# Decoder-layer kernel: spacing of the normalisation steps in the static plan, order of the expert matmul stages, and a shorter start-up of constants

A Trainium2 kernel in raw Bass, reviewed for correctness before it was run.

## The reference

~~~python
import numpy as np
import jax
import jax.numpy as jnp
def _softmax(x, axis=-1):
    return jax.nn.softmax(x, axis=axis)
def _gelu(x):
    return jax.nn.gelu(x, approximate=True)
def _silu(x):
    return jax.nn.silu(x)
def _sigmoid(x):
    return jax.nn.sigmoid(x)
def _layernorm(x, axis=-1, eps=1e-05):
    m = jnp.mean(x, axis=axis, keepdims=True)
    v = jnp.var(x, axis=axis, keepdims=True)
    return (x - m) / jnp.sqrt(v + eps)
def _scatter_add(tgt, idx, src, axis=0):
    return tgt.at[idx].add(src)
def _segment_sum(src, seg, n):
    return jax.ops.segment_sum(src, seg, n)
kernel_name = 'mk_decoder_preln_d1_seqx_r8_2b5d64'
def setup_inputs(seed: int=0):
    np.random.seed(seed)
    _w = jnp.asarray
    def _rec_inputs():
        import jax
        import jax.numpy as jnp
        _rk = jax.random.key(seed)
        x = -0.0003929 + 0.9999 * jax.random.normal(jax.random.fold_in(_rk, 1), (16, 128, 128), jnp.float32)
        _lenS = 128 - jax.random.randint(jax.random.fold_in(_rk, 7), (16,), 0, max(1, 128 // 4) + 1, jnp.int32)
        _lenS2 = 77 - jax.random.randint(jax.random.fold_in(_rk, 8), (16,), 0, max(1, 77 // 4) + 1, jnp.int32)
        _ctx_768P = jax.random.normal(jax.random.fold_in(_rk, 11), (16, 16, 96), jnp.float32)
        _ctx_768c = jax.random.dirichlet(jax.random.fold_in(_rk, 511), 0.3 * jnp.ones((16,), jnp.float32), (16, 77))
        _ctx_768t = jnp.einsum('bsk,bkd->bsd', _ctx_768c, _ctx_768P)
        _ctx_768t = _ctx_768t * jax.lax.rsqrt(jnp.mean(jnp.square(_ctx_768t)) + 1e-12) * 0.953939
        ctx_768 = 0.00095986 + 0.999812 * (_ctx_768t + 0.3 * jax.random.normal(jax.random.fold_in(_rk, 611), (16, 77, 96), jnp.float32))
        _validS = jnp.arange(128)[None, :] < _lenS[:, None]
        _validS2 = jnp.arange(77)[None, :] < _lenS2[:, None]
        _causal = jnp.tril(jnp.ones((128, 128), dtype=bool))
        mask_BxS2_bf1 = jnp.ones((16, 77), dtype=bool)
        return (x, ctx_768, mask_BxS2_bf1)
    x, ctx_768, mask_BxS2_bf1 = _rec_inputs()
    def _L0_attn_setup():
        import jax, jax.numpy as jnp
        import numpy as np
        def _wkv_scan(key, value, time_decay, time_first):
            w = -jnp.exp(time_decay)
            B, T, C = key.shape
            def step(carry, kv):
                num, den, mx = carry
                k, v = kv
                mo = jnp.maximum(mx, k + time_first)
                e1 = jnp.exp(mx - mo)
                e2 = jnp.exp(k + time_first - mo)
                out = (e1 * num + e2 * v) / (e1 * den + e2)
                ms = jnp.maximum(mx + w, k)
                e1s = jnp.exp(mx + w - ms)
                e2s = jnp.exp(k - ms)
                return ((e1s * num + e2s * v, e1s * den + e2s, ms), out)
            init = (jnp.zeros((B, C), key.dtype), jnp.zeros((B, C), key.dtype), jnp.full((B, C), -1e+38, key.dtype))
            kT = jnp.swapaxes(key, 0, 1)
            vT = jnp.swapaxes(value, 0, 1)
            _, outs = jax.lax.scan(step, init, (kT, vT))
            return jnp.swapaxes(outs, 0, 1)
        key = jax.random.key(seed)
        ks = jax.random.split(key, 10)
        B, T, C = (8, 256, 128)
        s = 1.0 / np.sqrt(C)
        return {'x': jax.random.normal(ks[0], (B, T, C), jnp.float32), 'wk': jax.random.normal(ks[1], (C, C), jnp.float32) * s, 'wv': jax.random.normal(ks[2], (C, C), jnp.float32) * s, 'wr': jax.random.normal(ks[3], (C, C), jnp.float32) * s, 'wo': jax.random.normal(ks[4], (C, C), jnp.float32) * s, 'time_decay': jax.random.normal(ks[5], (C,), jnp.float32) * 0.5, 'time_first': jax.random.normal(ks[6], (C,), jnp.float32) * 0.5, 'mix_k': jax.random.uniform(ks[7], (1, 1, C), jnp.float32), 'mix_v': jax.random.uniform(ks[8], (1, 1, C), jnp.float32), 'mix_r': jax.random.uniform(ks[9], (1, 1, C), jnp.float32)}
    _L0_attn_all = _L0_attn_setup()
    _L0_attn_in = {k: v for k, v in _L0_attn_all.items() if k in ('wk', 'wv', 'wr', 'wo', 'time_decay', 'time_first', 'mix_k', 'mix_v', 'mix_r')}
    del _L0_attn_all
    def _L0_xattn_setup():
        import jax, jax.numpy as jnp
        import numpy as np
        DIM = 128
        CTX_DIM = 96
        HEADS = 16
        key = jax.random.key(seed)
        ks = jax.random.split(key, 7)
        B, N, M = (4, 512, 32)
        x = jax.random.normal(ks[0], (B, N, DIM), dtype=jnp.float32)
        context = jax.random.normal(ks[1], (B, M, CTX_DIM), dtype=jnp.float32)
        context_mask = jnp.ones((B, M), dtype=bool)
        s_d = 1.0 / np.sqrt(DIM)
        s_c = 1.0 / np.sqrt(CTX_DIM)
        Wq = jax.random.normal(ks[2], (DIM, DIM), dtype=jnp.float32) * s_d
        Wk = jax.random.normal(ks[3], (CTX_DIM, DIM), dtype=jnp.float32) * s_c
        Wv = jax.random.normal(ks[4], (CTX_DIM, DIM), dtype=jnp.float32) * s_c
        Wo = jax.random.normal(ks[5], (DIM, DIM), dtype=jnp.float32) * s_d
        return {'x': x, 'context': context, 'context_mask': context_mask, 'Wq': Wq, 'Wk': Wk, 'Wv': Wv, 'Wo': Wo}
    _L0_xattn_all = _L0_xattn_setup()
    _L0_xattn_in = {k: v for k, v in _L0_xattn_all.items() if k in ('Wq', 'Wk', 'Wv', 'Wo')}
    del _L0_xattn_all
    def _L0_ffn_setup():
        import jax, jax.numpy as jnp
        import numpy as np
        ALPHA = 1.5
        TEMP = 1.0
        N_ITER = 25
        THRESH = 1e-09
        def entmax_bisect(X, alpha=ALPHA, n_iter=N_ITER):
            d = X.shape[-1]
            inv_am1 = 1.0 / (alpha - 1.0)
            Xs = X * (alpha - 1.0)
            max_val = jnp.max(Xs, axis=-1, keepdims=True)
            tau_lo = max_val - 1.0
            tau_hi = max_val - (1.0 / d) ** (alpha - 1.0)
            f_lo = jnp.sum(jnp.maximum(Xs - tau_lo, 0.0) ** inv_am1, axis=-1, keepdims=True) - 1.0
            def body(i, carry):
                tau_lo, dm, _ = carry
                dm = dm * 0.5
                tau_m = tau_lo + dm
                f_m = jnp.sum(jnp.maximum(Xs - tau_m, 0.0) ** inv_am1, axis=-1, keepdims=True) - 1.0
                tau_lo = jnp.where(f_m * f_lo >= 0.0, tau_m, tau_lo)
                return (tau_lo, dm, tau_m)
            dm0 = tau_hi - tau_lo
            _, _, tau_m = jax.lax.fori_loop(0, n_iter, body, (tau_lo, dm0, tau_lo))
            p = jnp.maximum(Xs - tau_m, 0.0) ** inv_am1
            return p / jnp.sum(p, axis=-1, keepdims=True)
        key = jax.random.key(seed)
        ks = jax.random.split(key, 8)
        B, S, D, E = (2, 128, 128, 8)
        F = 4 * D
        return {'x': jax.random.normal(ks[0], (B, S, D), jnp.float32), 'Wr': jax.random.normal(ks[1], (D, E), jnp.float32) * 0.02, 'br': jnp.zeros((E,), jnp.float32), 'W1': jax.random.normal(ks[2], (E, D, F), jnp.float32) * 0.02, 'b1': jnp.zeros((E, F), jnp.float32), 'W2': jax.random.normal(ks[3], (E, F, D), jnp.float32) * 0.02, 'b2': jnp.zeros((E, D), jnp.float32)}
    _L0_ffn_all = _L0_ffn_setup()
    _L0_ffn_in = {k: v for k, v in _L0_ffn_all.items() if k in ('Wr', 'br', 'W1', 'b1', 'W2', 'b2')}
    del _L0_ffn_all
    return {'x': x, 'ctx_768': ctx_768, 'mask_BxS2_bf1': mask_BxS2_bf1, 'L0_attn_wk': _L0_attn_in['wk'], 'L0_attn_wv': _L0_attn_in['wv'], 'L0_attn_wr': _L0_attn_in['wr'], 'L0_attn_wo': _L0_attn_in['wo'], 'L0_attn_time_decay': _L0_attn_in['time_decay'], 'L0_attn_time_first': _L0_attn_in['time_first'], 'L0_attn_mix_k': _L0_attn_in['mix_k'], 'L0_attn_mix_v': _L0_attn_in['mix_v'], 'L0_attn_mix_r': _L0_attn_in['mix_r'], 'L0_xattn_Wq': _L0_xattn_in['Wq'], 'L0_xattn_Wk': _L0_xattn_in['Wk'], 'L0_xattn_Wv': _L0_xattn_in['Wv'], 'L0_xattn_Wo': _L0_xattn_in['Wo'], 'L0_ffn_Wr': _L0_ffn_in['Wr'], 'L0_ffn_br': _L0_ffn_in['br'], 'L0_ffn_W1': _L0_ffn_in['W1'], 'L0_ffn_b1': _L0_ffn_in['b1'], 'L0_ffn_W2': _L0_ffn_in['W2'], 'L0_ffn_b2': _L0_ffn_in['b2']}
def reference(x, ctx_768, mask_BxS2_bf1, L0_attn_wk, L0_attn_wv, L0_attn_wr, L0_attn_wo, L0_attn_time_decay, L0_attn_time_first, L0_attn_mix_k, L0_attn_mix_v, L0_attn_mix_r, L0_xattn_Wq, L0_xattn_Wk, L0_xattn_Wv, L0_xattn_Wo, L0_ffn_Wr, L0_ffn_br, L0_ffn_W1, L0_ffn_b1, L0_ffn_W2, L0_ffn_b2):
    import jax
    import jax.numpy as jnp
    def _L0_attn_ref(x, wk, wv, wr, wo, time_decay, time_first, mix_k, mix_v, mix_r):
        import jax, jax.numpy as jnp
        import numpy as np
        def _wkv_scan(key, value, time_decay, time_first):
            w = -jnp.exp(time_decay)
            B, T, C = key.shape
            def step(carry, kv):
                num, den, mx = carry
                k, v = kv
                mo = jnp.maximum(mx, k + time_first)
                e1 = jnp.exp(mx - mo)
                e2 = jnp.exp(k + time_first - mo)
                out = (e1 * num + e2 * v) / (e1 * den + e2)
                ms = jnp.maximum(mx + w, k)
                e1s = jnp.exp(mx + w - ms)
                e2s = jnp.exp(k - ms)
                return ((e1s * num + e2s * v, e1s * den + e2s, ms), out)
            init = (jnp.zeros((B, C), key.dtype), jnp.zeros((B, C), key.dtype), jnp.full((B, C), -1e+38, key.dtype))
            kT = jnp.swapaxes(key, 0, 1)
            vT = jnp.swapaxes(value, 0, 1)
            _, outs = jax.lax.scan(step, init, (kT, vT))
            return jnp.swapaxes(outs, 0, 1)
        prev_x = jnp.pad(x, ((0, 0), (1, 0), (0, 0)))[:, :-1, :]
        k_in = x * mix_k + prev_x * (1.0 - mix_k)
        v_in = x * mix_v + prev_x * (1.0 - mix_v)
        r_in = x * mix_r + prev_x * (1.0 - mix_r)
        key = jnp.einsum('btc,dc->btd', k_in, wk)
        value = jnp.einsum('btc,dc->btd', v_in, wv)
        receptance = jax.nn.sigmoid(jnp.einsum('btc,dc->btd', r_in, wr))
        wkv = _wkv_scan(key, value, time_decay, time_first)
        rwkv = receptance * wkv
        return jnp.einsum('btc,dc->btd', rwkv, wo)
    def _L0_xattn_ref(x, context, context_mask, Wq, Wk, Wv, Wo):
        import jax, jax.numpy as jnp
        import numpy as np
        DIM = 128
        CTX_DIM = 96
        HEADS = 16
        B, N, _ = x.shape
        M = context.shape[1]
        hd = DIM // HEADS
        scale = hd ** (-0.5)
        q = (x @ Wq).reshape(B, N, HEADS, hd).transpose(0, 2, 1, 3)
        k = (context @ Wk).reshape(B, M, HEADS, hd).transpose(0, 2, 1, 3)
        v = (context @ Wv).reshape(B, M, HEADS, hd).transpose(0, 2, 1, 3)
        scores = jnp.einsum('bhid,bhjd->bhij', q, k) * scale
        max_neg = -jnp.finfo(scores.dtype).max
        scores = jnp.where(context_mask[:, None, None, :], scores, max_neg)
        attn = jax.nn.softmax(scores, axis=-1)
        out = jnp.einsum('bhij,bhjd->bhid', attn, v)
        out = out.transpose(0, 2, 1, 3).reshape(B, N, DIM)
        return out @ Wo
    def _L0_ffn_ref(x, Wr, br, W1, b1, W2, b2):
        import jax, jax.numpy as jnp
        import numpy as np
        ALPHA = 1.5
        TEMP = 1.0
        N_ITER = 25
        THRESH = 1e-09
        def entmax_bisect(X, alpha=ALPHA, n_iter=N_ITER):
            d = X.shape[-1]
            inv_am1 = 1.0 / (alpha - 1.0)
            Xs = X * (alpha - 1.0)
            max_val = jnp.max(Xs, axis=-1, keepdims=True)
            tau_lo = max_val - 1.0
            tau_hi = max_val - (1.0 / d) ** (alpha - 1.0)
            f_lo = jnp.sum(jnp.maximum(Xs - tau_lo, 0.0) ** inv_am1, axis=-1, keepdims=True) - 1.0
            def body(i, carry):
                tau_lo, dm, _ = carry
                dm = dm * 0.5
                tau_m = tau_lo + dm
                f_m = jnp.sum(jnp.maximum(Xs - tau_m, 0.0) ** inv_am1, axis=-1, keepdims=True) - 1.0
                tau_lo = jnp.where(f_m * f_lo >= 0.0, tau_m, tau_lo)
                return (tau_lo, dm, tau_m)
            dm0 = tau_hi - tau_lo
            _, _, tau_m = jax.lax.fori_loop(0, n_iter, body, (tau_lo, dm0, tau_lo))
            p = jnp.maximum(Xs - tau_m, 0.0) ** inv_am1
            return p / jnp.sum(p, axis=-1, keepdims=True)
        B, S, D = x.shape
        xt = x.reshape(B * S, D)
        logits = (xt @ Wr + br) / TEMP
        gates = entmax_bisect(logits)
        gates = jnp.where(gates > THRESH, gates, 0.0)
        h = jax.nn.relu(jnp.einsum('td,edf->etf', xt, W1) + b1[:, None, :])
        y = jnp.einsum('etf,efd->etd', h, W2) + b2[:, None, :]
        out = jnp.einsum('etd,te->td', y, gates)
        return out.reshape(B, S, D)
    x = x + _L0_attn_ref(_layernorm(x, axis=-1), L0_attn_wk, L0_attn_wv, L0_attn_wr, L0_attn_wo, L0_attn_time_decay, L0_attn_time_first, L0_attn_mix_k, L0_attn_mix_v, L0_attn_mix_r)
    x = x + _L0_xattn_ref(_layernorm(x, axis=-1), ctx_768, mask_BxS2_bf1, L0_xattn_Wq, L0_xattn_Wk, L0_xattn_Wv, L0_xattn_Wo)
    x = x + _L0_ffn_ref(_layernorm(x, axis=-1), L0_ffn_Wr, L0_ffn_br, L0_ffn_W1, L0_ffn_b1, L0_ffn_W2, L0_ffn_b2)
    return x
_drawn_inputs = setup_inputs
def setup_inputs(seed=0):
    import zlib
    import numpy as np
    out = dict(_drawn_inputs(seed))
    spreads = {'L0_ffn_br': (0.0, 0.51), 'L0_ffn_b1': (0.0, 0.757), 'L0_ffn_b2': (0.0, 0.1)}
    factors = {}
    for name, (base, spread) in spreads.items():
        noise = np.random.default_rng([zlib.crc32(name.encode()), seed]).standard_normal(out[name].shape)
        drawn = base * np.exp(spread * noise) if base else spread * noise
        out[name] = jnp.asarray(drawn.astype(out[name].dtype))
    for name, factor in factors.items():
        out[name] = (out[name] * factor).astype(out[name].dtype)
    return out
~~~

## The kernel before

This version passed the check below.

Parts that the change does not touch are left out, as marked.

~~~python
from contextlib import ExitStack
import concourse.bass as bass
from concourse import mybir
F32 = mybir.dt.float32
F32R = mybir.dt.float32r
BF16 = mybir.dt.bfloat16
U8 = mybir.dt.uint8
ALU = mybir.AluOpType
ACT = mybir.ActivationFunctionType
AX_X = mybir.AxisListType.X
P = 128
B, T, C = 16, 128, 128
SIZES = (4, 4, 4, 4)
G = len(SIZES)
START = [sum(SIZES[:g]) for g in range(G)]
GB = max(SIZES)
N = GB * T
TP = T + 1
NPAD = GB * TP
M, CTX = 77, 96
H, HD = 16, 8
QH = 4
NQ = H // QH
SQ = QH * M
KT = -(-SQ // P)
SP = KT * P
E, F = 8, 512
FT = F // P
NS = E * FT
NEWTON = 6
PROBS = 4
EPS = 1e-5
THRESH = 1e-9
NEG = -1e38
MASKED = 3.3895313892515355e38
PACK = {}
_at = 0
for _name, _n in (("ident", P), ("qmask", QH), ("vmask", KT * H), ("cols", 5), ("wkT", C), ("wvT", C),
                  ("wrT", C), ("woT", C), ("Wq", C), ("Wo", C), ("Wr", E), ("b1", NS), ("b2", E)):
    PACK[_name] = (_at, _at + _n)
    _at += _n
PACKED = _at
def mixing_steps(g, t):
    return {
        0: [("stats", 0, g, None)],
        1: [("norm", 0, g, None), ("turn", 0, g, None)],
        3: [("key", g)],
        4: [("value", g)],
        5: [("receptance", g), ("maximum", g)],
        6: [("exponents", g)],
        9: [("scans", g)],
        12: [("mix", g)],
        13: [("inverse", g)],
        14: [("rwkv", g)],
        16: [("mixed", g)],
        18: [("stats", 1, g, None)],
        20: [("norm", 1, g, None), ("turn", 1, g, None)],
        22: [("query", g)],
    }.get(t, [])
MIXING_TICKS = 23
def attention_steps(g, t):
    out = []
    units = NQ * SIZES[g]
    if 0 <= t - 5 < units:
        out.append(("probs_v", g, t - 5))
    if t % NQ == 0 and t < units:
        out.append(("context", g, t // NQ))
    if 0 <= t - 1 < units:
        out.append(("scores", g, t - 1))
    if 0 <= t - 3 < units:
        out.append(("turn_probs", g, t - 3))
    for after, what in ((10, [("turn_heads", g)]), (12, [("attended", g), ("stats", 2, g)]),
                        (14, [("norm", 2, g), ("turn", 2, g)])):
        b, rest = divmod(t - after, NQ)
        if rest == 0 and 0 <= b < SIZES[g]:
            out += [(*w, b) for w in what]
    if t == units + 12:
        out.append(("router", g))
    if 0 <= t - units - 13 <= NEWTON:
        out.append(("threshold", g, t - units - 13))
    return out
DOWN_LAG, GATE_LAG = 2, 8
EXPERT_TICKS = NS + GATE_LAG - FT + 1
def expert_steps(g, t):
    out = []
    if t < NS:
        out.append(("hidden", g, t))
    if 0 <= t - DOWN_LAG < NS:
        out.append(("down", g, t - DOWN_LAG))
    e, rest = divmod(t - GATE_LAG, FT)
    if rest == 0 and 0 <= e < E:
        out.append(("gated", g, e))
    if t == EXPERT_TICKS - 1:
        out.append(("store", g))
    return out
def plan():
    mixing_at, attention_at, experts_at = {0: 0}, {0: MIXING_TICKS}, {}
    mixing_at[1] = MIXING_TICKS
    at = MIXING_TICKS + NQ * SIZES[0] + 13
    for g in range(G):
        experts_at[g] = at
        attention_at[g + 1], mixing_at[g + 2] = at, at
        at += NS
    steps = []
    for t in range(at + EXPERT_TICKS - NS):
        for g in range(G):
            if 0 <= t - experts_at[g] < EXPERT_TICKS:
                steps += expert_steps(g, t - experts_at[g])
        for g in range(G):
            if t >= attention_at[g]:
                steps += attention_steps(g, t - attention_at[g])
        for g in range(G):
            if t >= mixing_at[g]:
                steps += mixing_steps(g, t - mixing_at[g])
    return steps
def build(nc, x, ctxT, mask, pack, wkv96, br, w1, w2, out):
    steps = plan()
    nth = {}
    seen = {}
    for st in steps:
        seen[st[0]] = seen.get(st[0], 0) + 1
        nth[st] = seen[st[0]]
    SHARED = ("turn", "key", "value", "receptance", "mixed", "query", "context", "probs_v",
              "turn_heads", "attended", "router", "gated")
    shared = {st: i for i, st in enumerate(s for s in steps if s[0] in SHARED)}
    with ExitStack() as ctx:
        def sb(name, shape, dt=F32):
            return ctx.enter_context(nc.sbuf_tensor(name, shape, dt))
        def ps(name):
            return ctx.enter_context(nc.psum_tensor(name, [P, 512], F32))
        def sem(name):
            return ctx.enter_context(nc.semaphore(name))
        resid = sb("resid", [P, B, C])
        pk = sb("pk", [P, PACKED])
# ... lines 135 to 139 left out
        w1_lo = sb("w1_lo", [P, E * F], F32R)
        w2_sb = sb("w2_sb", [P, NS * C])
        mask_u8 = sb("mask_u8", [P, B * M], U8)
        mask_bias = sb("mask_bias", [P, B, M], BF16)
        ones_b = sb("ones_b", [P, P], BF16)
        ones_f = sb("ones_f", [1, P])
        half_neg = sb("half_neg", [P, GB])
        mix_c = sb("mix_c", [P, 3])
        w_now = sb("w_now", [P, 3, C])
        w_before = sb("w_before", [P, 3, C])
        decay_w = sb("decay_w", [P, 1])
        decay_row = sb("decay_row", [P, NPAD])
        bn = sb("bn", [P, B, 6])
        mv = sb("mv", [P, 3, B, 2])
        var_e = sb("var_e", [P, 3, B])
        rstd = sb("rstd", [P, 3, B])
        xn = sb("xn", [P, B, C])
        xT1 = sb("xT1", [P, 2, NPAD])
        xT2 = sb("xT2", [P, N])
        xT3 = sb("xT3", [P, N])
        x_hi = sb("x_hi", [P, 2, N], F32R)
        x_lo = sb("x_lo", [P, 2, N], F32R)
        k_sb = sb("k_sb", [P, NPAD])
        v_sb = sb("v_sb", [P, NPAD])
        er = sb("er", [P, N])
        mx = sb("mx", [P, NPAD])
        ex = sb("ex", [P, 4, NPAD])
        ev = sb("ev", [P, NPAD])
        num = sb("num", [P, NPAD])
        den = sb("den", [P, NPAD])
# ... lines 170 to 173 left out
        qT = sb("qT", [P, 2, N])
        ctx4 = sb("ctx4", [CTX, 2, SP])
        kbd = sb("kbd", [P, 3, SQ])
        vbd = sb("vbd", [P, 3, KT * H * (HD + 1)])
        smax = sb("smax", [P, 2, QH])
        prob = sb("prob", [P, PROBS, SP])
        probT = sb("probT", [P, 3, SP])
        rsum = sb("rsum", [P, 2, QH])
        heads = sb("heads", [P, 2, C])
# ... lines 183 to 198 left out
        x_in = [sem(f"x_in{g}") for g in range(G)]
        pack_in, ctx_in, small_in = sem("pack_in"), sem("ctx_in"), sem("small_in")
        w1_in, w2_in = [sem(f"w1_in{e}") for e in range(E)], sem("w2_in")
        w1_split = sem("w1_split")
        pool_step = sem("pool_step")
        pool_const, dve_const, act_const = sem("pool_const"), sem("dve_const"), sem("act_const")
        dve_step = sem("dve_step")
        stats_ready, rstd_ready, normed = sem("stats_ready"), sem("rstd_ready"), sem("normed")
        full = [sem("full0"), sem("full1")]
# ... lines 208 to 220 left out
        stored = sem("stored")
        def part(name):
            return pk[:, PACK[name][0]:PACK[name][1]]
        ident = part("ident")
        cols = part("cols")
        first = cols[:, 1:2]
        def now(t):
            return t.rearrange("p (b t) -> p b t", t=TP)[:, :, 1:TP]
        def before(t):
            return t.rearrange("p (b t) -> p b t", t=TP)[:, :, 0:T]
        def pads(t):
            return t.rearrange("p (b t) -> p b t", t=TP)[:, :, 0:1]
        def by_batch(t):
# ... lines 234 to 251 left out
        def wait_down(eng, i):
            if i % FT == FT - 1:
                eng.wait_ge(y_full, i // FT + 1)
            else:
                eng.wait_ge(hid_used, i // FT * (FT - 1) + i % FT + 1)
        def batches(g, b):
            return range(START[g], START[g] + SIZES[g]) if b is None else range(START[g] + b, START[g] + b + 1)
        def group_of(i):
            g = max(g for g in range(G) if START[g] <= i)
            return g, i - START[g]
        def unit(n):
            g, b = group_of(n // NQ)
            return g, NQ * b + n % NQ
        block = ctx.enter_context(nc.Block())
        @block.sync
        def _(sp):
            sp.dma_start(resid[:, 0:SIZES[0], :], x[:, 0:SIZES[0], :]).then_inc(x_in[0], 16)
            sp.dma_start(pk[:, :], pack).then_inc(pack_in, 16)
            sp.dma_start(w96[:, :], wkv96).then_inc(ctx_in, 16)
            sp.dma_start(ctx_sb[:, :, :], ctxT).then_inc(ctx_in, 16)
            sp.dma_start(br_sb[:, :], br).then_inc(small_in, 16)
            for q in range(NQ):
                sp.dma_start(mask_u8[32 * q:32 * q + 1, :], mask).then_inc(small_in, 16)
            for g in range(1, G):
                at = slice(START[g], START[g] + SIZES[g])
                sp.dma_start(resid[:, at, :], x[:, at, :]).then_inc(x_in[g], 16)
            for e in range(E):
                if e >= 2:
                    sp.wait_ge(w1_split, e - 1)
                sp.dma_start(w1_raw[:, e % 2, :], w1[:, e * F:(e + 1) * F]).then_inc(w1_in[e], 16)
                if e == 1:
                    sp.dma_start(w2_sb[:, :], w2).then_inc(w2_in, 16)
            for g in range(G):
                wait_moved(sp, ("gated", g, E - 1))
                at = slice(START[g], START[g] + SIZES[g])
                sp.dma_start(out[:, at, :], resid[:, at, :]).then_inc(stored, 16)
            sp.wait_ge(stored, 16 * G)
        @block.gpsimd
        def _(pool):
            chain = [0]
            def link(ins):
                chain[0] += 1
                ins.then_inc(pool_step, 1)
                pool.wait_ge(pool_step, chain[0])
            nc.gpsimd.memset(half_neg[:, :], -0.5)
            nc.gpsimd.memset(xT1[:, :, :], 0.0)
            nc.gpsimd.memset(ex[:, :, :], 0.0)
            nc.gpsimd.memset(v_sb[:, :], 0.0)
            nc.gpsimd.memset(ev[:, :], 0.0)
            nc.gpsimd.memset(k_sb[:, :], NEG)
            nc.gpsimd.memset(prob[:, :, :], 0.0)
            nc.gpsimd.memset(ctx4[:, :, :], 0.0)
            nc.gpsimd.memset(ones_b[:, :], 1.0)
            link(nc.gpsimd.memset(ones_f[:, :], 1.0))
            nc.gpsimd.memset(var_e[:, :, :], 1.0).then_inc(pool_const, 1)
            def split_w1(e):
                pool.wait_ge(w1_in[e], 16)
                hi, raw = w1_hi[:, e * F:(e + 1) * F], w1_raw[:, e % 2, :]
                link(nc.gpsimd.tensor_copy(hi, raw))
                nc.gpsimd.tensor_tensor(w1_lo[:, e * F:(e + 1) * F], raw, hi.bitcast(F32), ALU.subtract)\
                    .then_inc(w1_split, 1)
            def stats(st):
                _, k, g, b = st
                pool.wait_ge(stats_ready, nth[st])
                at = batches(g, b)
                lo, hi = at[0], at[-1] + 1
                v = var_e[:, k, lo:hi]
                link(nc.gpsimd.tensor_scalar(v, mv[:, k, lo:hi, 1], EPS, 1.0, ALU.add, ALU.mult))
                nc.gpsimd.tensor_tensor(rstd[:, k, lo:hi], v, half_neg[:, 0:hi - lo], ALU.pow)\
                    .then_inc(rstd_ready, 1)
            def replicate(i):
                if i == 0:
                    pool.wait_ge(ctx_in, 32)
                if i >= 2:
                    wait_full(pool, ("context", *group_of(i - 2)))
                nc.gpsimd.tensor_copy(ctx4[:, i % 2, 0:SQ].rearrange("p (h m) -> p h m", m=M),
                                      ctx_sb[:, i:i + 1, :].broadcast_to([CTX, QH, M]))\
                    .then_inc(ctx4_ready, 1)
            early = 0
            for st in steps:
                if st[0] == "stats":
                    stats(st)
                if st[0] == "stats" and st[1] == 0 and st[2] == 0:
                    replicate(0)
                    replicate(1)
                if st[0] == "context" and START[st[1]] + st[2] + 2 < B:
                    replicate(START[st[1]] + st[2] + 2)
                if st[0] in ("key", "scores") and early < E:
                    split_w1(early)
                    early += 1
        @block.scalar
        def _(act):
            act.wait_ge(pack_in, 16)
            nc.scalar.activation(decay_w[:, :], cols[:, 0:1], ACT.Exp).then_inc(act_const, 1)
            act.wait_ge(pool_const, 1)
            def turn(st):
                _, k, g, b = st
                wait_full(act, st)
                src = shared_bank(st)
                if k == 0:
                    if g >= 2:
                        wait_full(act, ("receptance", g - 2))
                    moved(nc.scalar.activation(now(xT1[:, g % 2, 0:npad(g)]), by_batch(src[:, 0:tok(g)]), ACT.Copy),
                          st)
                elif k == 1:
                    if g >= 1:
                        wait_full(act, ("query", g - 1))
                    moved(nc.scalar.activation(xT2[:, 0:tok(g)], src[:, 0:tok(g)], ACT.Copy), st)
                else:
# ... lines 361 to 363 left out
                    if g >= 2:
                        act.wait_ge(z_full, NS * (g - 1))
                    nc.scalar.activation(x_hi[:, g % 2, at], src[:, 0:T], ACT.Copy).then_inc(hi_ready, 1)
                    moved(nc.scalar.activation(xT3[:, at], src[:, 0:T], ACT.Copy), st)
            def key(st):
                g = st[1]
                wait_full(act, st)
                if g >= 1:
                    act.wait_ge(mixing_read, g)
                moved(nc.scalar.activation(now(k_sb[:, 0:npad(g)]), by_batch(shared_bank(st)[:, 0:tok(g)]), ACT.Copy), st)
            def value(st):
                g = st[1]
                wait_full(act, st)
                moved(nc.scalar.activation(now(v_sb[:, 0:npad(g)]), by_batch(shared_bank(st)[:, 0:tok(g)]), ACT.Copy), st)
            def receptance(st):
                wait_full(act, st)
                n = tok(st[1])
                moved(nc.scalar.activation(er[:, 0:n], shared_bank(st)[:, 0:n], ACT.Exp, scale=-1.0), st)
            def exponents(st):
                g = st[1]
                for i in range(2):
                    act.wait_ge(exponents_ready, 2 * g + i + 1)
                    part2 = ex[:, 2 * i:2 * i + 2, 0:npad(g)].rearrange("p e (b t) -> p e b t", t=TP)[:, :, :, 1:TP]
                    nc.scalar.activation(part2, part2, ACT.Exp).then_inc(exps_ready, 1)
            def query(st):
                g = st[1]
                wait_full(act, st)
# ... lines 391 to 394 left out
            def scores(st):
                u = nth[st] - 1
                act.wait_ge(scores_read, u + 1)
                pr = prob[:, u % PROBS, 0:SQ]
                nc.scalar.activation(pr, pr, ACT.Exp).then_inc(exp_ready, 1)
            def turn_probs(st):
                u = nth[st] - 1
                act.wait_ge(probs_turned, u + 1)
                if u >= 3:
                    wait_full(act, ("probs_v", *unit(u - 3)))
                nc.scalar.activation(probT[:, u % 3, :], bank_p[:, 0:SP], ACT.Copy).then_inc(probT_ready, 1)
            def turn_heads(st):
                i = nth[st] - 1
                wait_full(act, st)
                if i >= 2:
                    wait_full(act, ("attended", *group_of(i - 2)))
                moved(nc.scalar.activation(headsT[:, i % 2, :], shared_bank(st)[:, 0:C], ACT.Copy), st)
            def router(st):
                g = st[1]
                wait_full(act, st)
                if g >= 1:
                    act.wait_ge(gates_ready, g)
                n = SIZES[g]
                moved(nc.scalar.activation(xs[:, 0:n, :], shared_bank(st)[:, 0:n * E]
                                           .rearrange("p (b e) -> p b e", e=E), ACT.Copy, scale=0.5), st)
            def hidden(st):
                i, s, n = nth[st] - 1, st[2], tok(st[1])
                act.wait_ge(z_full, i + 1)
                if i >= 4:
                    wait_down(act, i - 4)
                nc.scalar.activation(hid[:, i % 4, 0:n], bank_z[i % 2][:, 0:n], ACT.Relu,
                                     bias=part("b1")[:, s:s + 1]).then_inc(hid_ready, 1)
            def down(st):
                _, g, s = st
                if s % FT < FT - 1:
                    return
                e = s // FT
                i = E * g + e
                act.wait_ge(y_full, i + 1)
                if i >= 2:
                    wait_full(act, ("gated", (i - 2) // E, (i - 2) % E))
                n = tok(g)
                nc.scalar.activation(yT[:, i % 2, 0:n], bank_y[:, 0:n], ACT.Identity,
                                     bias=part("b2")[:, e:e + 1]).then_inc(y_ready, 1)
            run = {"turn": turn, "key": key, "value": value, "receptance": receptance, "exponents": exponents,
                   "query": query, "scores": scores, "turn_probs": turn_probs, "turn_heads": turn_heads,
                   "router": router, "hidden": hidden, "down": down}
            for st in steps:
                if st[0] in run:
                    run[st[0]](st)
        @block.vector
        def _(dve):
            chain = [0]
            def link(ins):
                chain[0] += 1
                ins.then_inc(dve_step, 1)
                dve.wait_ge(dve_step, chain[0])
            v = nc.vector
            v.memset(decay_row[:, :], 0.0).then_inc(dve_step, 1)
            chain[0] += 1
            dve.wait_ge(pack_in, 16)
            dve.wait_ge(pool_const, 1)
            link(v.tensor_scalar(mix_c[:, :], cols[:, 2:5], -1.0, 1.0, ALU.mult, ALU.add))
            for i, name in enumerate(("wkT", "wvT", "wrT")):
                v.tensor_scalar(w_now[:, i, :], part(name), cols[:, 2 + i:3 + i], None, ALU.mult)
                ins = v.tensor_scalar(w_before[:, i, :], part(name), mix_c[:, i:i + 1], None, ALU.mult)
            ins.then_inc(dve_const, 1)
            dve.wait_ge(act_const, 1)
            v.tensor_scalar(now(decay_row[:, :]), now(decay_row[:, :]), decay_w[:, 0:1], None, ALU.subtract)\
                .then_inc(dve_step, 1)
            v.memset(pads(decay_row[:, :]), NEG).then_inc(dve_step, 1)
            chain[0] += 2
            def consts():
                dve.wait_ge(small_in, 16 * (NQ + 1))
                for q in range(NQ):
                    v.tensor_scalar(mask_bias[32 * q:32 * q + 1, :, :].rearrange("p b m -> p (b m)"),
                                    mask_u8[32 * q:32 * q + 1, :], -1.0, MASKED, ALU.add, ALU.mult)\
                        .then_inc(dve_const, 1)
                for i in range(3):
                    v.tensor_copy(vbd[:, i, :].rearrange("p (k d) -> p k d", d=HD + 1)[:, :, HD], part("vmask"))
            def stats(st):
                _, k, g, b = st
                if k == 0:
                    dve.wait_ge(x_in[g], 16)
                for i in batches(g, b):
                    ins = v.bn_stats(bn[:, i, :], resid[:, i, :])
                link(ins)
                for i in batches(g, b):
                    ins = v.bn_aggr(mv[:, k, i, :], bn[:, i, :])
                ins.then_inc(stats_ready, 1)
            def norm(st):
                _, k, g, b = st
                dve.wait_ge(rstd_ready, nth[st])
                for i in batches(g, b):
                    ins = v.tensor_scalar(xn[:, i, :], resid[:, i, :], mv[:, k, i, 0:1], rstd[:, k, i:i + 1],
                                          ALU.subtract, ALU.mult)
                ins.then_inc(normed, 1)
            def turn(st):
                _, k, g, b = st
                if k == 2:
                    wait_moved(dve, st)
                    if g >= 2:
                        dve.wait_ge(z_full, NS * (g - 1))
                    at = slice(b * T, b * T + T)
                    v.tensor_tensor(x_lo[:, g % 2, at], xT3[:, at], x_hi[:, g % 2, at].bitcast(F32),
                                    ALU.subtract).then_inc(lo_ready, 1)
            def maximum(st):
                g = st[1]
                n = npad(g)
                wait_moved(dve, ("key", g))
                if g == 0:
                    dve.wait_ge(dve_step, chain[0])
                link(v.tensor_tensor_scan(mx[:, 0:n], decay_row[:, 0:n], k_sb[:, 0:n], NEG, ALU.add, ALU.max))
            def exponents(st):
                g = st[1]
                n = npad(g)
                e = [now(ex[:, i, 0:n]) for i in range(4)]
                kk, old, new = now(k_sb[:, 0:n]), before(mx[:, 0:n]), now(mx[:, 0:n])
                a = by_batch(ta[:, 0:tok(g)])
                v.scalar_tensor_tensor(e[0], old, decay_w[:, 0:1], new, ALU.subtract, ALU.subtract)
                v.tensor_tensor(e[1], kk, new, ALU.subtract).then_inc(exponents_ready, 1)
                link(v.scalar_tensor_tensor(a, kk, first, old, ALU.add, ALU.subtract))
                v.tensor_scalar(e[2], a, -1.0, 0.0, ALU.mult, ALU.min)
                v.tensor_scalar(e[3], a, 0.0, None, ALU.min).then_inc(exponents_ready, 1)
            def scans(st):
                g = st[1]
                n = npad(g)
                dve.wait_ge(exps_ready, 2 * g + 1)
                wait_moved(dve, ("value", g))
                link(v.tensor_tensor(now(ev[:, 0:n]), now(ex[:, 1, 0:n]), now(v_sb[:, 0:n]), ALU.mult))
                v.tensor_tensor_scan(den[:, 0:n], ex[:, 0, 0:n], ex[:, 1, 0:n], 0.0, ALU.mult, ALU.add)
                link(v.tensor_tensor_scan(num[:, 0:n], ex[:, 0, 0:n], ev[:, 0:n], 0.0, ALU.mult, ALU.add))
            def mix(st):
                g = st[1]
                n, m = npad(g), tok(g)
                dve.wait_ge(exps_ready, 2 * g + 2)
                a, b_, c = (by_batch(t[:, 0:m]) for t in (ta, tb, tc))
                v.tensor_tensor(a, now(ex[:, 2, 0:n]), before(num[:, 0:n]), ALU.mult)
                v.tensor_tensor(b_, now(ex[:, 3, 0:n]), now(v_sb[:, 0:n]), ALU.mult)
                link(v.tensor_tensor(c, now(ex[:, 2, 0:n]), before(den[:, 0:n]), ALU.mult))
                v.tensor_tensor(a, a, b_, ALU.add)
                link(v.tensor_tensor(c, c, now(ex[:, 3, 0:n]), ALU.add))
                wait_moved(dve, ("receptance", g))
                v.scalar_tensor_tensor(tb[:, 0:m], er[:, 0:m], 1.0, tc[:, 0:m], ALU.add, ALU.mult)\
                    .then_inc(mixing_read, 1)
            def inverse(st, part=(0, 1)):
                g = st[1]
                m = tok(g)
                dve.wait_ge(mixing_read, g + 1)
                at = slice(part[0] * m // 2, part[1] * m // 2)
                v.reciprocal(tc[:, at], tb[:, at]).then_inc(inverted, 1)
            def rwkv_(st):
# ... lines 547 to 551 left out
                dve.wait_ge(inverted, 2 * (g + 1))
                v.tensor_tensor(rwkv[:, 0:m], ta[:, 0:m], tc[:, 0:m], ALU.mult).then_inc(rwkv_ready, 1)
            def mixed(st):
                g = st[1]
                wait_full(dve, st)
                r = resid[:, START[g]:START[g] + SIZES[g], :]
                moved(v.tensor_tensor(r, r, by_batch(shared_bank(st)[:, 0:tok(g)]), ALU.add), st)
                wait_moved(dve, st)
            def context(st):
# ... lines 561 to 567 left out
                v.tensor_tensor(kbd[:, i % 3, :].rearrange("p (h m) -> p h m", m=M),
                                src[:, 0:M].rearrange("p (o m) -> p o m", o=1).broadcast_to([P, QH, M]),
                                part("qmask").rearrange("p (h o) -> p h o", o=1).broadcast_to([P, QH, M]),
                                ALU.mult).then_inc(context_ready, 1)
                moved(v.tensor_tensor(
                    vbd[:, i % 3, :].rearrange("p (k d) -> p k d", d=HD + 1)[:, :, 0:HD],
                    src[:, P:P + KT * C].rearrange("p (k d) -> p k d", d=HD),
                    part("vmask").rearrange("p (k o) -> p k o", o=1).broadcast_to([P, KT * H, HD]),
                    ALU.mult), st)
            def scores(st):
                u = nth[st] - 1
                dve.wait_ge(scores_full, u + 1)
                s = bank_s[u % 2][:, 0:SQ].rearrange("p (h m) -> p h m", m=M)
                link(v.tensor_reduce(smax[:, u % 2, :], s, AX_X, ALU.max))
                if u >= PROBS:
                    dve.wait_ge(probs_turned, u - PROBS + 1)
                v.tensor_tensor(prob[:, u % PROBS, 0:SQ].rearrange("p (h m) -> p h m", m=M), s,
                                smax[:, u % 2, :].rearrange("p (h o) -> p h o", o=1).broadcast_to([P, QH, M]),
                                ALU.subtract).then_inc(scores_read, 1)
            def probs_v(st):
                _, g, u = st
# ... lines 589 to 591 left out
                rs = rsum[:, u % 2, :].rearrange("p (h o) -> p h o", o=1)
                link(v.reciprocal(rs, o[:, :, HD:HD + 1]))
                if u % NQ == 0 and i >= 2:
                    wait_full(dve, ("turn_heads", *group_of(i - 2)))
                q = u % NQ
                moved(v.tensor_tensor(heads[:, i % 2, q * QH * HD:(q + 1) * QH * HD]
                                      .rearrange("p (h d) -> p h d", d=HD),
                                      o[:, :, 0:HD], rs.broadcast_to([P, QH, HD]), ALU.mult), st)
            def attended(st):
                _, g, b = st
                wait_full(dve, st)
                r = resid[:, START[g] + b, :]
                moved(v.tensor_tensor(r, r, shared_bank(st)[:, 0:C], ALU.add), st)
                wait_moved(dve, st)
            def wide(t, n):
                return t.rearrange("p (b o) -> p b o", o=1).broadcast_to([P, n, E])
            def router(st):
                g = st[1]
                n = SIZES[g]
                wait_moved(dve, st)
                link(v.tensor_reduce(top[:, 0:n], xs[:, 0:n, :], AX_X, ALU.max))
                v.tensor_tensor(xs[:, 0:n, :], xs[:, 0:n, :], wide(top[:, 0:n], n), ALU.subtract)
                link(v.memset(tau[:, 0:n], -1.0))
            def threshold(st):
                _, g, i = st
                n = SIZES[g]
                d, a, a2 = diff[:, 0:n, :], above[:, 0:n, 0, :], above[:, 0:n, 1, :]
                t, s1, s2, iv = tau[:, 0:n], sums[:, 0:n, 0], sums[:, 0:n, 1], inv[:, 0:n]
                link(v.tensor_tensor(d, xs[:, 0:n, :], wide(t, n), ALU.subtract))
                v.tensor_scalar(a, d, 0.0, None, ALU.max)
                link(v.scalar_tensor_tensor(a2, d, 0.0, d, ALU.max, ALU.mult))
                link(v.tensor_reduce(sums[:, 0:n, :], above[:, 0:n, :, :], AX_X, ALU.add))
                if i < NEWTON:
                    link(v.reciprocal(iv, s1))
                    link(v.scalar_tensor_tensor(iv, s2, -1.0, iv, ALU.add, ALU.mult))
                    link(v.scalar_tensor_tensor(t, iv, 0.5, t, ALU.mult, ALU.add))
                else:
                    link(v.reciprocal(iv, s2))
                    link(v.tensor_tensor(a, a2, wide(iv, n), ALU.mult))
                    v.scalar_tensor_tensor(gates[:, g % 2, 0:n, :], a, THRESH, a, ALU.is_gt, ALU.mult)\
                        .then_inc(gates_ready, 1)
            def gated(st):
# ... lines 634 to 640 left out
                for b in range(SIZES[g]):
                    r = resid[:, START[g] + b, :]
                    ins = v.scalar_tensor_tensor(r, src[:, b * C:(b + 1) * C], gates[:, g % 2, b, e:e + 1], r,
                                                 ALU.mult, ALU.add)
                moved(ins, st)
            run = {"stats": stats, "norm": norm, "turn": turn, "maximum": maximum,
                   "exponents": exponents, "scans": scans, "mix": mix, "inverse": inverse, "rwkv": rwkv_,
                   "threshold": threshold, "mixed": mixed, "context": context, "scores": scores, "probs_v": probs_v,
                   "attended": attended, "router": router, "gated": gated}
# ... lines 650 to 653 left out
        def _(pe):
            mm = nc.tensor.matmul
            pe.wait_ge(pack_in, 16)
            pe.wait_ge(dve_const, 1)
            pe.wait_ge(pool_const, 1)
            def turn(st):
                _, k, g, b = st
                pe.wait_ge(normed, nth[st])
                wait_bank(pe, st)
                for n, i in enumerate(batches(g, b)):
                    ins = nc.tensor.transpose(shared_bank(st)[:, n * T:(n + 1) * T], xn[:, i, :], ident)
                fill_done(ins, st)
            def project(st, i):
                g = st[1]
                wait_moved(pe, ("turn", 0, g, None))
                wait_bank(pe, st)
                dst, src = by_batch(shared_bank(st)[:, 0:tok(g)]), xT1[:, g % 2, 0:npad(g)]
                mm(dst, w_now[:, i, :], now(src), start=True, stop=False)
                fill_done(mm(dst, w_before[:, i, :], before(src), start=False, stop=True), st)
            def mixed(st):
                g = st[1]
                pe.wait_ge(rwkv_ready, g + 1)
                wait_bank(pe, st)
                for b in range(SIZES[g]):
                    ins = mm(shared_bank(st)[:, b * C:(b + 1) * C], rwkv[:, b * T:(b + 1) * T], part("woT"),
                             start=True, stop=True)
                fill_done(ins, st)
            def query(st):
                wait_moved(pe, ("turn", 1, st[1], None))
                wait_bank(pe, st)
                n = tok(st[1])
                fill_done(mm(shared_bank(st)[:, 0:n], part("Wq"), xT2[:, 0:n], start=True, stop=True), st)
            def context(st):
                i = nth[st] - 1
# ... lines 688 to 693 left out
                for k in range(KT):
                    ins = mm(dst[:, P + k * C:P + (k + 1) * C], ctx4[:, i % 2, k * P:(k + 1) * P],
                             w96[:, C:2 * C], start=True, stop=True)
                fill_done(ins, st)
            def scores(st):
# ... lines 699 to 702 left out
                if u == 0:
                    wait_moved(pe, ("query", g))
                if q == 0:
                    pe.wait_ge(context_ready, i + 1)
                if n == 0:
                    pe.wait_ge(dve_const, 1 + NQ)
                if n >= 2:
                    pe.wait_ge(scores_read, n - 1)
                rows = slice(32 * q, 32 * q + 32)
                dst = bank_s[n % 2][:, 0:SQ]
                mm(dst, qT[rows, g % 2, b * T:(b + 1) * T], kbd[rows, i % 3, :], start=True, stop=False)
                mm(dst.rearrange("p (h m) -> p h m", m=M), ones_b[32 * q:32 * q + 1, :],
                   mask_bias[32 * q:32 * q + 1, i:i + 1, :].broadcast_to([1, QH, M]),
                   start=False, stop=True).then_inc(scores_full, 1)
            def turn_probs(st):
# ... lines 718 to 721 left out
                for k in range(KT):
                    ins = nc.tensor.transpose(bank_p[:, k * P:(k + 1) * P], prob[:, n % PROBS, k * P:(k + 1) * P],
                                              ident)
                ins.then_inc(probs_turned, 1)
# ... lines 726 to 751 left out
            def router(st):
                g = st[1]
                for b in range(SIZES[g]):
                    wait_moved(pe, ("turn", 2, g, b))
                wait_bank(pe, st)
                for b in range(SIZES[g]):
# ... lines 758 to 761 left out
            def hidden(st):
# ... lines 763 to 775 left out
                mm(z, w1_hi[:, at], hi, start=False, stop=True).then_inc(z_full, 1)
            def down(st):
                _, g, s = st
                n = nth[st] - 1
# ... lines 780 to 806 left out
def kernel(x, ctx_768, mask_BxS2_bf1, L0_attn_wk, L0_attn_wv, L0_attn_wr, L0_attn_wo, L0_attn_time_decay,
# ... lines 808 to 836 left out
    args = [nc.dram_tensor(n, a.shape, mybir.dt.from_np(a.dtype), kind="ExternalInput").ap()
            for n, a in arrays.items()]
    args.append(nc.dram_tensor("out", (T, B, C), F32, kind="ExternalOutput").ap())
# ... lines 840 to 843 left out
~~~

## The change

The change trims stalls in a hand-scheduled kernel. Each layer norm's `norm` step now stands one tick before the transpose that consumes it, so the tensor engine is less likely to wait for it. In the expert phase the second matmul of an older tile is issued before the first matmul of a new one. At start-up GpSimd clears only the pad columns that are really read, and the vector engine computes the first group's statistics before it prepares the mixing weights.

~~~diff
--- before.py
+++ after.py
@@ -42,23 +42,25 @@
 PACKED = _at
 def mixing_steps(g, t):
     return {
         0: [("stats", 0, g, None)],
-        1: [("norm", 0, g, None), ("turn", 0, g, None)],
-        3: [("key", g)],
-        4: [("value", g)],
-        5: [("receptance", g), ("maximum", g)],
-        6: [("exponents", g)],
+        1: [("norm", 0, g, None)],
+        2: [("turn", 0, g, None)],
+        4: [("key", g)],
+        5: [("value", g)],
+        6: [("receptance", g), ("maximum", g)],
+        7: [("exponents", g)],
         9: [("scans", g)],
         12: [("mix", g)],
         13: [("inverse", g)],
         14: [("rwkv", g)],
         16: [("mixed", g)],
         18: [("stats", 1, g, None)],
-        20: [("norm", 1, g, None), ("turn", 1, g, None)],
-        22: [("query", g)],
+        20: [("norm", 1, g, None)],
+        21: [("turn", 1, g, None)],
+        23: [("query", g)],
     }.get(t, [])
-MIXING_TICKS = 23
+MIXING_TICKS = 24
 def attention_steps(g, t):
     out = []
     units = NQ * SIZES[g]
     if 0 <= t - 5 < units:
@@ -69,9 +71,9 @@
         out.append(("scores", g, t - 1))
     if 0 <= t - 3 < units:
         out.append(("turn_probs", g, t - 3))
     for after, what in ((10, [("turn_heads", g)]), (12, [("attended", g), ("stats", 2, g)]),
-                        (14, [("norm", 2, g), ("turn", 2, g)])):
+                        (13, [("norm", 2, g)]), (14, [("turn", 2, g)])):
         b, rest = divmod(t - after, NQ)
         if rest == 0 and 0 <= b < SIZES[g]:
             out += [(*w, b) for w in what]
     if t == units + 12:
@@ -82,12 +84,12 @@
 DOWN_LAG, GATE_LAG = 2, 8
 EXPERT_TICKS = NS + GATE_LAG - FT + 1
 def expert_steps(g, t):
     out = []
+    if 0 <= t - DOWN_LAG < NS:
+        out.append(("down", g, t - DOWN_LAG))
     if t < NS:
         out.append(("hidden", g, t))
-    if 0 <= t - DOWN_LAG < NS:
-        out.append(("down", g, t - DOWN_LAG))
     e, rest = divmod(t - GATE_LAG, FT)
     if rest == 0 and 0 <= e < E:
         out.append(("gated", g, e))
     if t == EXPERT_TICKS - 1:
@@ -293,18 +295,17 @@
                 chain[0] += 1
                 ins.then_inc(pool_step, 1)
                 pool.wait_ge(pool_step, chain[0])
             nc.gpsimd.memset(half_neg[:, :], -0.5)
-            nc.gpsimd.memset(xT1[:, :, :], 0.0)
-            nc.gpsimd.memset(ex[:, :, :], 0.0)
-            nc.gpsimd.memset(v_sb[:, :], 0.0)
-            nc.gpsimd.memset(ev[:, :], 0.0)
-            nc.gpsimd.memset(k_sb[:, :], NEG)
-            nc.gpsimd.memset(prob[:, :, :], 0.0)
-            nc.gpsimd.memset(ctx4[:, :, :], 0.0)
+            nc.gpsimd.memset(ctx4[:, :, SQ:SP], 0.0)
             nc.gpsimd.memset(ones_b[:, :], 1.0)
-            link(nc.gpsimd.memset(ones_f[:, :], 1.0))
-            nc.gpsimd.memset(var_e[:, :, :], 1.0).then_inc(pool_const, 1)
+            nc.gpsimd.memset(ones_f[:, :], 1.0)
+            nc.gpsimd.memset(prob[:, :, SQ:SP], 0.0)
+            for t, value in ((xT1[:, 0, :], 0.0), (xT1[:, 1, :], 0.0), (ex[:, 0, :], 0.0), (ex[:, 1, :], 0.0),
+                             (ev[:, :], 0.0), (k_sb[:, :], NEG)):
+                ins = nc.gpsimd.memset(pads(t), value)
+            ins.then_inc(pool_const, 1)
+            pool.wait_ge(pool_const, 1)
             def split_w1(e):
                 pool.wait_ge(w1_in[e], 16)
                 hi, raw = w1_hi[:, e * F:(e + 1) * F], w1_raw[:, e % 2, :]
                 link(nc.gpsimd.tensor_copy(hi, raw))
@@ -449,22 +450,23 @@
                 chain[0] += 1
                 ins.then_inc(dve_step, 1)
                 dve.wait_ge(dve_step, chain[0])
             v = nc.vector
-            v.memset(decay_row[:, :], 0.0).then_inc(dve_step, 1)
-            chain[0] += 1
-            dve.wait_ge(pack_in, 16)
-            dve.wait_ge(pool_const, 1)
-            link(v.tensor_scalar(mix_c[:, :], cols[:, 2:5], -1.0, 1.0, ALU.mult, ALU.add))
-            for i, name in enumerate(("wkT", "wvT", "wrT")):
-                v.tensor_scalar(w_now[:, i, :], part(name), cols[:, 2 + i:3 + i], None, ALU.mult)
-                ins = v.tensor_scalar(w_before[:, i, :], part(name), mix_c[:, i:i + 1], None, ALU.mult)
-            ins.then_inc(dve_const, 1)
-            dve.wait_ge(act_const, 1)
-            v.tensor_scalar(now(decay_row[:, :]), now(decay_row[:, :]), decay_w[:, 0:1], None, ALU.subtract)\
-                .then_inc(dve_step, 1)
-            v.memset(pads(decay_row[:, :]), NEG).then_inc(dve_step, 1)
-            chain[0] += 2
+            def weights():
+                v.memset(decay_row[:, :], 0.0).then_inc(dve_step, 1)
+                chain[0] += 1
+                dve.wait_ge(pack_in, 16)
+                dve.wait_ge(pool_const, 1)
+                link(v.tensor_scalar(mix_c[:, :], cols[:, 2:5], -1.0, 1.0, ALU.mult, ALU.add))
+                for i, name in enumerate(("wkT", "wvT", "wrT")):
+                    v.tensor_scalar(w_now[:, i, :], part(name), cols[:, 2 + i:3 + i], None, ALU.mult)
+                    ins = v.tensor_scalar(w_before[:, i, :], part(name), mix_c[:, i:i + 1], None, ALU.mult)
+                ins.then_inc(dve_const, 1)
+                dve.wait_ge(act_const, 1)
+                v.tensor_scalar(now(decay_row[:, :]), now(decay_row[:, :]), decay_w[:, 0:1], None, ALU.subtract)\
+                    .then_inc(dve_step, 1)
+                v.memset(pads(decay_row[:, :]), NEG).then_inc(dve_step, 1)
+                chain[0] += 2
             def consts():
                 dve.wait_ge(small_in, 16 * (NQ + 1))
                 for q in range(NQ):
                     v.tensor_scalar(mask_bias[32 * q:32 * q + 1, :, :].rearrange("p b m -> p (b m)"),
@@ -481,8 +483,10 @@
                 link(ins)
                 for i in batches(g, b):
                     ins = v.bn_aggr(mv[:, k, i, :], bn[:, i, :])
                 ins.then_inc(stats_ready, 1)
+                if (k, g) == (0, 0):
+                    weights()
             def norm(st):
                 _, k, g, b = st
                 dve.wait_ge(rstd_ready, nth[st])
                 for i in batches(g, b):
~~~

## The check

The check is the build for the chip, then a run in the instruction-level simulator with its race detector on. The run must end, and the outputs must be finite and agree with the reference within bounds. The ways it can end:

A. it passes
B. a data race: two accesses to the same memory (SBUF, PSUM or DRAM) that nothing orders, a PSUM bank conflict among them
C. a semaphore race: a wait that different increments can meet, or an increment or clear that is not ordered with a wait and can change what the wait sees
D. deadlock or hang: instructions wait on each other for ever, whether the build finds the cycle, the simulator stops, or the run times out
E. NaN or inf turns up in an output or on the way
F. wrong values: finite, but they differ from the reference by more than the check allows
G. a read of memory that was never written or still holds another tile's data, or an access out of bounds
H. the build refuses the kernel: no space, an operand or instruction that the hardware rules do not allow, or a check of the builder such as low-precision accumulation
I. the chip stops the program with an error

## The review, before the run

**Counted waits against step order (the riskiest part).** `norm` waits `rstd_ready` at `nth[st]` of the norm, while the increments come in `stats` order. PE `turn` waits `normed` at its own `nth`. Separating the three steps is safe only if their sequences interleave identically.

`attention_at[g]` equals `mixing_at[g+1]`, so one local clock serves both (M for mixing, A for attention):
- stats: M 0, A 12, A 16, M 18, A 20, A 24.
- norm: M 1, A 13, A 17, M 20, A 21, A 25.
- turn: M 2, A 14, A 18, M 21, A 22, A 26.

All three read M0 A0 A1 M1 A2 A3, with no ties in a tick. The shortest phase is 16+13 = 29 ticks, so A3 at 26 finishes before the next M0. The counts match.

**Plan length.** The last mixing step, `query`, is at 23 and `MIXING_TICKS` is 24. It precedes the first `context` (local 0) and `scores` (local 1). `router` at 28 follows the last `turn` at 26. The last `threshold` at 35 precedes the first `gated`, at 37 in phase 0 and 40 later.

**Shared PSUM banks.** `shared` is recomputed from the new list, so bank choice and counts follow it. Visible waits name the same step or an earlier one, for example `("receptance", g - 2)`, `("query", g - 1)` and `mixing_read` at g. No cycle appears.

**`down` before `hidden`.**
- At tick t, `down(t-2)` needs ACT `hidden(t-2)`, two ticks earlier.
- ACT `hidden(t)` frees its `hid` slot through `wait_down(act, i - 4)`, and that `down` is earlier still.
- ACT `down` at s%4==3 waits `y_full` from a PE step at the same list position.
- Its `yT` slot needs `gated` e-2 at tick 4e, against tick 4e+5.
- The order among the downs and among the hiddens is unchanged, also where two groups overlap, so `hid_used`, `y_full` and `z_full` keep their meaning.

**Reduced memsets.** The simulator fills unwritten bytes with NaN, so every dropped region that is read needs a writer.
- `xT1`: `before()` reads the pad, which is cleared in both slots; ACT writes all of `now()`.
- `k_sb`: the `maximum` scan reads all 516 columns; the pads hold NEG.
- `ex` 0 and 1 and `ev`: pads are cleared, and the scans read them. `ex` 2 and 3 are read only through `now()`, and the ACT Exp covers `1:TP`.
- `v_sb`: its memset is gone, but the visible readers in `scans` and `mix` use `now(v_sb…)`.
- `prob` and `ctx4`: columns 308 to 383 are cleared; 0 to 307 are written per unit or by `replicate`.
- `var_e`: `tensor_scalar` writes each slice before `pow` reads it.

**Ordering of those memsets.** `pool_const` is raised once, by the last pad memset. Covering the earlier ones relies on in-order completion on GpSimd, which the old version also needed for `xT1` and `ex`. PE and ACT wait for it at the start, DVE in `weights()`, and GpSimd itself before reading `half_neg`. DVE's early `stats` touches only `resid`, `bn` and `mv`.

**`weights()` inside the first `stats`.** `("stats", 0, 0, None)` is the first step. The `dve_step` count runs stats 1, memset 2, `mix_c` 3, decay subtract 4, pad memset 5. The code adds five to `chain`, so `maximum` waits for 5. `dve_const` gets its first increment here. `act_const` needs only `pack_in`, and `pool_const` needs nothing from DVE, so there is no cycle.

**`consts()`.** Its call lies in omitted lines. If it ran ahead of the step loop, it would raise `dve_const` before `weights()` did. The four omitted lines after the DVE `run` table fit just the usual loop and `@block.tensor`, so the call most likely sits inside a later step such as `rwkv` or `context`.

**Numerics.** The operands and operations on data are the same; only their issue order moved.

The place that deserves the least trust is the `nth` pairing of stats, norm and turn. The tables above close it.

A 0.92, B 0.02, C 0.01, D 0.02, E 0.01, F 0.005, G 0.01, H 0.005, I 0.00
Forecast: A

## The result

The version passed the check.

## Which parts matter

Each of these was run through the same check:

- the change without its part at lines 46 to 50 (from `1: [("norm", 0, g, None), ("turn", 0, g, None)],`) of the kernel before: passed the check
- the change without its part at lines 297 to 306 (from `nc.gpsimd.memset(xT1[:, :, :], 0.0)`) of the kernel before: failed with a data race ("RaceCondition: Single-core race (core 0) / WRITE(var_e) without proper synchronization with prior op WRITE(var_e) which is Pool instruction #15, but this WRITE is only synchronized with Pool instructions through #14. / Prior Instruction I-101 :  PL Memset wait:S[pool_step]>=1 out=[dt.float32@var_e_set:[[48, 128], [1, 48]]] mode=Const constant=1065353216  update:S[pool_const]++1")
- the change without its part at lines 453 to 485 (from `v.memset(decay_row[:, :], 0.0).then_inc(dve_step, 1)`) of the kernel before: passed the check

## Why

The change passed, and the runs with a part left out show that one of its parts depends on another.

**Pool's constants and the first statistics.** In the kernel before, GpSimd ended its set-up with `nc.gpsimd.memset(var_e[:, :, :], 1.0).then_inc(pool_const, 1)` and did not wait for it. The first `stats` then wrote the same buffer through `tensor_scalar(v, ...)`. The only order between these two Pool instructions went through another engine. DVE ran `dve.wait_ge(pool_const, 1)` in its preamble, later raised `stats_ready`, and Pool waited for `stats_ready`.

The change moves that DVE wait into `weights()`, which runs after the first group's `ins.then_inc(stats_ready, 1)`. The first increment of `stats_ready` then says nothing about `pool_const`. The run with the old memsets and the new DVE order fails on this: the write of `var_e` is "only synchronized with Pool instructions through #14", and the memset is #15. The opposite mix, new memsets with the old DVE preamble, passed: it has no memset of `var_e` to order, and the old chain was there as well.

The new memset block closes the gap in two ways. It drops the memset of `var_e`, so nothing is overwritten, and it adds `pool.wait_ge(pool_const, 1)`. By reading, dropping the memset would be enough. The `link` on the first `tensor_scalar` also stands before the `pow` that reads `half_neg`, and the tool's message counts a wait as covering all earlier Pool instructions. No run separates the two.

**Initialised bytes.** The smaller memsets hold because each reader of a pad has a writer. `before()` reads pad columns of `xT1`, and both slots are cleared. The scans read whole rows of `k_sb`, `ex` 0 and 1 and `ev`, whose pads are cleared. `prob` and `ctx4` keep `SQ:SP`. In the lines printed, `v_sb` and `ex` 2 and 3 are read only in columns `1:TP` of each batch, through `now()` or by the slice in ACT's `exponents`. Dropping `(ev[:, :], 0.0)` from the list would leave the `num` scan reading pad columns that nothing writes (not run).

**DVE's own count.** With `weights()` inside `stats`, `dve_step` runs: statistics 1, `decay_row` memset 2, `mix_c` 3, decay subtraction 4, pad memset 5. The two `chain[0] +=` lines moved along, so `link` on `mix_c` waits for 3 and `maximum` for 5. Without the first of them, `link` would wait for 2, and nothing would order the reads of `mix_c` in `w_before` (not run).

**Counted pairing of stats, norm and turn.** `norm` waits for `rstd_ready` at `nth[st]` of the norm. With M for a mixing step and A for an attention step, each of the three kinds appears as M0 A0 A1 M1 A2 A3 in every phase where both run. Had the attention norm gone to `after` 12, A2 would fall on tick 20 with M1. Attention steps are listed first, so the norms would swap against the statistics and A2 would read `rstd` one count early (not run). The run with lines 46 to 50 restored passed, so the early spacing of group steps is not needed for correctness.

**Down before hidden.** Of the `hidden` steps, `down(t-2)` needs `hidden(t-2)`, issued two ticks before, and the slot that `hidden(t)` takes is freed by an earlier `down`. No run isolates this part, nor the other moved ticks: `turn` 1 at 21, `query` at 23 and `norm` 2 at 13.

## On a chip

The pass does not show that any stall became shorter, and nothing shown measures that. Letting one `pool_const` increment stand for all earlier memsets fits the Trainium skill's "GPSIMD Engine Reference", which says that an instruction completes only when all eight cores are done and that each core takes up its next instruction after its share of the last; nothing shown tries this exact pattern on a chip.

## The review in hindsight

The forecast was right. It rested mainly on the tabulation of stats, norm and turn as "M0 A0 A1 M1 A2 A3", together with the search for a writer of every pad.

There is one omission, though what the review states there is true. For the moved DVE code the review says that "DVE's early `stats` touches only `resid`, `bn` and `mv`". That asks what DVE touches, not what its old wait had been ordering for Pool. Under `var_e` it checks only that "`tensor_scalar` writes each slice before `pow` reads it". The lost edge from Pool's last memset through `pool_const` and `stats_ready` back to Pool's first `tensor_scalar` is never named, though with the old memset block its loss makes the check fail. The old line `nc.gpsimd.memset(var_e[:, :, :], 1.0).then_inc(pool_const, 1)`, with no Pool wait behind it, showed this before any run.

The place given the least trust, the `nth` pairing, holds by the table. The run that failed lay elsewhere.

## What to carry to other kernels

When a wait is moved later in one engine's stream, list every semaphore that this engine raises between the old place and the new one, and ask which other engines were ordered through it, the engine that raised the awaited semaphore included. Off the tensor engine, where an instruction reads or overwrites bytes that an earlier instruction of the same engine wrote, look for the semaphore wait or explicit drain that orders the two; here that order came only by way of another engine. Review edits that move a wait and edits that remove a buffer's early write together, since one can be safe only because of the other.
